# A change to a kernel

A Trainium2 kernel in raw Bass. Each change is traced through the code before it is run; then its result is given, and at the end why.

## The inputs

From the reference program:

~~~python
kernel_name = 'mk_seq_postln_d2_jaxref_r8_af72a7'
~~~

The reference program's inputs, by name, type and shape:

~~~text
L0_attn_x: float32 [2, 1024, 256]
L0_attn_Wq: float32 [256, 256]
L0_attn_bq: float32 [256]
L0_attn_Wk: float32 [256, 64]
L0_attn_bk: float32 [64]
L0_attn_Wv: float32 [256, 64]
L0_attn_bv: float32 [64]
L0_attn_Wo: float32 [256, 256]
L0_attn_bo: float32 [256]
L0_attn_alpha: float32 [16]
L0_ffn_weight: float32 [256, 256]
L0_ffn_bias: float32 [256]
L1_attn_Wq: float32 [256, 256]
L1_attn_bq: float32 [256]
L1_attn_Wk: float32 [256, 256]
L1_attn_bk: float32 [256]
L1_attn_Wv: float32 [256, 256]
L1_attn_bv: float32 [256]
L1_attn_Wo: float32 [256, 256]
L1_attn_bo: float32 [256]
L1_ffn_gate_w: float32 [8, 256]
L1_ffn_wg: float32 [8, 256, 128]
L1_ffn_wu: float32 [8, 256, 128]
L1_ffn_wd: float32 [8, 128, 256]
L1_ffn_sg: float32 [256, 256]
L1_ffn_su: float32 [256, 256]
L1_ffn_sd: float32 [256, 256]
~~~

## The kernel

This version passes the check below. Parts that the changes do not touch are left out, as marked.

~~~python
from contextlib import ExitStack
import numpy as np
import concourse.bass as bass
from concourse import mybir
F32 = mybir.dt.float32
BF16 = mybir.dt.bfloat16
I32 = mybir.dt.int32
U32 = mybir.dt.uint32
ACT = mybir.ActivationFunctionType
ALU = mybir.AluOpType
AX = mybir.AxisListType
P = 128
C = 256
T = 1024
NB = 2
TPB = T // P
CT = 4
CH = CT * P
NT = NB * TPB
NC = NT // CT
HEADS = 16
HD = 16
GH = 4
NG = HEADS // GH
NI = NB * NG
# ... lines 26 to 28 left out
KEYS_OF = {0: 1, 1: GH}
TILES = {0: 3, 1: 4}
# ... lines 31 to 33 left out
Q_PARTS = (0, 0, 0, 1, 1, 2)
K_PARTS = (0, 1, 2, 0, 1, 0)
NSLOT = len(Q_PARTS)
ROWS = NSLOT * HD
KDIM = ROWS + 3
NY = HEADS + NG
# ... lines 40 to 42 left out
class Count:
    def __init__(self, eng, sem, base=0):
        self.eng, self.sem, self.base, self.n = eng, sem, base, 0
# ... lines 46 to 48 left out
    def then(self, ins):
        self.inc(ins)
        self.eng.wait_ge(self.sem, FIRST + self.base + self.n)
def build(nc, a, out):
    ctx = ExitStack()
    with ctx:
        def sb(name, shape, dt=F32):
            return ctx.enter_context(nc.sbuf_tensor(name, shape, dt))
        def sem(name):
            return ctx.enter_context(nc.semaphore(name))
        ps = ctx.enter_context(nc.psum_tensor("ps", [P, 8, 512], F32))
# ... lines 60 to 68 left out
        vres = sb("vres", [P, NI, TPB, GH * HD])
        raw = sb("raw", [P, CH])
        vstat = sb("vstat", [P, 2, TPB, GH, 32])
# ... lines 72 to 79 left out
        b_v = sb("b_v0", [P, NG * HD])
# ... lines 81 to 83 left out
        alpha = sb("alpha", [P, NY])
        hsum = sb("hsum", [P, 12])
        hsumb = sb("hsumb", [P, 32], BF16)
        parity = sb("parity", [P, 2])
        stats = sb("stats", [P, 2, CT, 6])
# ... lines 89 to 94 stand in the diff
        norms = sb("norms", [P, NC])
        guard = sb("guard", [P, 4])
        flag = sb("flag", [P, 1], I32)
        tq = parts_mem[:, 0:6144].bitcast(BF16).rearrange("p (m t n) -> p m t n", m=3, t=2)
        tk = parts_mem[:, 6144:12288].bitcast(BF16).rearrange("p (m t n) -> p m t n", m=3, t=2)
        tk0 = parts_mem[:, 6144:9216].bitcast(BF16).rearrange("p (m t n) -> p m t n", m=3, t=1)
        spare = parts_mem[:, 9216:12288]
# ... lines 102 to 107 stand in the diff
        wd = parts_mem[:, 4096:6144].rearrange("p (e n) -> p e n", e=EXPERTS)
        sg = parts_mem[:, 6144:6656].rearrange("p (k n) -> p k n", k=2)
        su = parts_mem[:, 6656:7168].rearrange("p (k n) -> p k n", k=2)
        sd = parts_mem[:, 7168:7680].rearrange("p (k n) -> p k n", k=2)
        qT = ops_mem[:, 0:4096].bitcast(BF16).rearrange("p (b h n) -> p b h n", b=2, h=GH)
        kT = ops_mem[:, 4096:8192].bitcast(BF16).rearrange("p (b h n) -> p b h n", b=2, h=GH)
# ... lines 114 to 142 left out
        ysp = probs_mem[:, 5120:5360].bitcast(BF16).rearrange("p (b t n) -> p b t n", b=2, t=CT)
# ... lines 144 to 163 left out
        def loop_sem(name, by=FIRST):
# ... lines 165 to 167 left out
        def alone(eng):
            eng.sem_inc(s_alone, 1)
        def on(engine):
            def keep(f):
                programs[engine].append(f)
                return f
            return keep
# ... lines 175 to 200 left out
        def loaded(eng, group):
            eng.wait_ge(s_load[group], 16 * len(loads[group]))
        @on("sync")
        def _(sp):
            for group, copies in loads.items():
                for dst, src in copies:
                    sp.dma_start(dst, src).then_inc(s_load[group], 16)
# ... lines 208 to 215 left out
        class Norm:
# ... lines 217 to 220 left out
            def sum(self, banks, summed, c=None, w=None):
                c, w = self.c if c is None else c, self.w if w is None else w
                nc.vector.tensor_tensor(w, ps[:, banks:banks + 2, :].rearrange("p k (t n) -> p (k t) n", n=C),
                                        xres[:, bass.ds(c * CT, CT), :], ALU.add).then_inc(summed, 1)
# ... lines 225 to 256 left out
        def mxfp4(k, x, o, rows, buffers, between=None):
# ... lines 258 to 284 left out
        def chunks(eng, body):
# ... lines 286 to 297 left out
        def add_bias(m, layer, s_xb):
            nc.gpsimd.tensor_tensor(x_of(m), x_of(m), b_o[layer][:, None, :].to_broadcast([P, CT, C]),
                                    ALU.add).then_inc(s_xb, 1)
        def stage_y(pool, m, layer, s_proj, s_yst, s_xb):
            pool.wait_ge(s_proj, FIRST + m)
            alone(pool)
            nc.gpsimd.tensor_tensor(yst, y_of(m, 0), y_of(m, 1), ALU.add).then_inc(s_yst, 1)
# ... lines 305 to 312 left out
        class FirstChunk:
# ... lines 314 to 336 left out
            def sum(self, dve, m=0):
# ... lines 338 to 346 left out
                dve.sem_inc(self.s_proj, 1)
                dve.sem_inc(self.s_summed, 1)
            def norm(self, dve):
                self.of = Norm(dve, 0, self.s_dve_norm, first_w, 1)
                self.of.stats()
                dve.sem_inc(self.s_scale, 1)
# ... lines 353 to 355 left out
        class Gates:
# ... lines 357 to 367 left out
            def exp(self, act, m):
                act.wait_ge(self.s_shift, FIRST + m + 1)
                nc.scalar.activation(small[:, 2, 0:32], small[:, 1, 0:32], ACT.Exp).then_inc(self.s_soft, 1)
# ... lines 371 to 440 left out
            def first_xT(self, dve):
# ... lines 442 to 444 left out
                dve.sem_inc(self.s_xt_ps, 1)
                dve.wait_ge(self.s_half_xT, 2)
                dve.sem_inc(self.s_xT, 1)
                dve.wait_ge(self.s_unused, 1)
# ... lines 449 to 454 stand in the diff
        def decide(dve):
            nc.vector.tensor_reduce(guard[:, 0:1], alpha[:, 0:HEADS], AX.X, ALU.max, apply_absolute_value=True
# ... lines 457 to 459 left out
        def head():
            NTL = TILES[0]
            NU = NTL * NC
            s_yn = loop_sem("s_yn")
            s_a, s_a_read, s_rot, s_kept, s_sq = sem("s_a0"), sem("s_a_read"), sem("s_rot0"), sem("s_kept"), sem("s_sq0")
            s_n2, s_n2_read = sem("s_n2"), sem("s_n2_read")
            s_ysp, s_ynt, s_ynk = sem("s_ysp"), sem("s_ynt"), sem("s_ynk")
            s_bc, s_qn = sem("s_bc"), sem("s_qn")
# ... lines 468 to 470 left out
            A, R, S, N = 0, 2, 4, 7
            LATER = 7
            ORDER = [(m, n) for m in range(NC) for n in range(NTL + 1) if n < NTL or m < 2] + [(2, NTL), (3, NTL)]
            AT = {mn: o for o, mn in enumerate(ORDER)}
            def unit(u):
                return u // NTL, u % NTL
            def part(u, term):
                m, n = unit(u)
# ... lines 479 to 488 stand in the diff
                def room(m, n):
                    if AT[m, n] >= 2:
                        pe.wait_ge(s_a_read, AT[m, n] - 1)
                def projected(u):
                    m, n = unit(u)
                    room(m, n)
                    for kk in range(2):
                        last = nc.tensor.matmul(ps[:, A + AT[m, n] % 2, :], w0qkv[:, kk, n * P:(n + 1) * P],
                                                xT0[:, kk, m * CH:(m + 1) * CH], start=kk == 0, stop=kk == 1)
                    last.then_inc(s_a, 1)
                def values(m):
                    room(m, NTL)
                    for t in range(CT):
                        for kk in range(2):
                            last = nc.tensor.matmul(ps[:, A + AT[m, NTL] % 2, t * 64:(t + 1) * 64],
                                                    xT0[:, kk, m * CH + t * P:m * CH + (t + 1) * P],
                                                    w0qkv[:, kk, 3 * P:3 * P + 64], start=kk == 0, stop=kk == 1)
                    last.then_inc(s_a, 1)
# ... lines 507 to 511 left out
                def rotate(u):
                    pe.wait_ge(s_a_read, AT[unit(u)] + 1)
                    nc.tensor.matmul(ps[:, R + u % 2, :], perm[:, :], u_sin[:, u % 2, :], start=False, stop=True
                                     ).then_inc(s_rot, 1)
# ... lines 516 to 524 stand in the diff
                                                hsum[:, 0:8] if n < 2 else hsum[:, 8:12], start=True, stop=True)
# ... lines 526 to 532 stand in the diff
                                                   ysp[:, m % 2, t, :], identb[:, :])
                    last.then_inc(s_ynt, 1)
                def spread_factors(u):
                    m, n = unit(u)
                    pe.wait_ge(s_ynk, m + 1)
                    if u >= 3:
                        pe.wait_ge(s_rest, u - 2)
                    nc.tensor.matmul(ps[:, S + u % 3, :], spread[:, n, :], ynT[:, m % 2, :], start=True, stop=True
                                     ).then_inc(s_bc, 1)
                loaded(pe, "qkv")
                for u in range(NU):
# ... lines 544 to 555 left out
                    if u >= 2:
                        if u == 2:
                            loaded(pe, "head")
                        lengths(u - 2)
                    if u < 2 * NTL and u % NTL == NTL - 1:
                        values(u // NTL)
                rotate(NU - 1)
# ... lines 563 to 584 stand in the diff
                    nc.scalar.activation(sq0[:, u % 8, :], ps[:, R + u % 2, :], ACT.Square).then_inc(s_sq, 1)
                def keep_hi(u):
                    act.wait_ge(s_qn, u + 1)
                    nc.scalar.copy(part(u, 0), ps[:, S + u % 3, :]).then_inc(s_hi, 1)
# ... lines 589 to 594 stand in the diff
                        act.wait_ge(s_bc, NTL * (m - 1))
                    nc.scalar.copy(ynT[:, m % 2, :], turned_factors(m)).then_inc(s_ynk, 1)
                for u in range(NU):
                    if u >= LATER and (u - LATER) % NTL == 0:
                        keep_factors((u - LATER) // NTL)
                    if u >= 1:
                        keep(u - 1)
                    if u >= LATER:
                        keep_hi(u - LATER)
                    if u >= LATER + 1:
                        keep_mid(u - LATER - 1)
# ... lines 606 to 621 stand in the diff
                keep_mid(10)
                keep_mid(11)
                loaded(act, "late")
            @on("gpsimd")
            def _(pool):
                nc.gpsimd.memset(vstat[:, 0, :, :, HD:32], 1.0)
                nc.gpsimd.memset(vstat[:, 1, :, :, 0:HD], 1.0)
                nc.gpsimd.memset(rsum[:, :, :, :], 0.0)
                for u in range(NU):
# ... lines 631 to 636 stand in the diff
                def turned(u):
                    m, n = unit(u)
                    dve.wait_ge(s_a, AT[m, n] + 1)
                    dve.wait_ge(s_begun, u + 1)
                    for o, r in ((ps[:, R + u % 2, :], 0), (u_sin[:, u % 2, :], 1)):
                        last = vec.scalar_tensor_tensor(out=o, in0=ps[:, A + AT[m, n] % 2, :],
# ... lines 643 to 645 left out
                    last.then_inc(s_a_read, 1)
                def normalised(u):
                    dve.wait_ge(s_bc, u + 1)
                    dve.wait_ge(s_kept, u + 1)
                    vec.tensor_tensor(ps[:, S + u % 3, :], ps[:, S + u % 3, :], rot(u), ALU.mult).then_inc(s_qn, 1)
# ... lines 651 to 656 left out
                def values(m):
                    dve.wait_ge(s_a, AT[m, NTL] + 1)
                    dst = vres[:, m // 2 * NG:(m // 2 + 1) * NG, m % 2 * CT:(m % 2 + 1) * CT, 0:HD]
                    bias = b_v[:, :].rearrange("p (g n) -> p g n", g=NG)
                    bank = A + AT[m, NTL] % 2
                    for t in range(CT):
                        last = vec.tensor_tensor(dst[:, :, t, :],
# ... lines 664 to 679 stand in the diff
                    k = Count(dve, s_yn, m * YN_COUNT + YN_HALF)
# ... lines 681 to 695 stand in the diff
                for u in range(NU):
                    turned(u)
                    if u < 2 * NTL and u % NTL == NTL - 1:
                        if u < NTL:
                            loaded(dve, "head")
                            decide(dve)
                        values(u // NTL)
                    if u >= LATER:
# ... lines 704 to 727 stand in the diff
                less_hi(10)
# ... lines 729 to 735 stand in the diff
                yield
            return banks_free
# ... lines 738 to 749 left out
        class Operands:
            def __init__(self, layer):
                self.layer = layer
# ... lines 753 to 762 stand in the diff
                s = self.s_stacked[buf]
                sp.wait_ge(s_parts[self.layer], TILES[self.layer] * 2 * (b + 1))
                if i >= 2:
                    sp.wait_ge(self.s_scores, NEXP * (i - 1))
                for n in range(NSLOT):
                    for j in range(2):
                        sp.dma_start(qT[n * HD:n * HD + HD, buf, j::2, :],
                                     tq[32 * g + HD * j:32 * g + HD * j + HD, Q_PARTS[n], :, toks]).then_inc(s, 16)
                    if self.layer == 0:
                        sp.dma_start(kT[n * HD:n * HD + HD, buf, 0, :],
                                     tk0[32 * g:32 * g + HD, K_PARTS[n], 0, toks]).then_inc(s, 16)
                        continue
                    for j in range(2):
# ... lines 776 to 785 stand in the diff
            def no_shift(self, sp):
                for h in range(GH):
                    sp.dma_start(shiftT[32 * h:32 * h + 3, :, :],
# ... lines 789 to 797 stand in the diff
            if layer == 1:
                s_over, s_guard = sem("s_over"), sem("s_guard")
# ... lines 800 to 808 left out
            def fill(dve):
                vec = nc.vector
                dve.wait_ge(ops.s_zero, 16 * GH)
                for b in range(NB):
                    for h in range(GH):
# ... lines 814 to 821 left out
                        for r in range(NR):
                            g, t = r // TPB, r % TPB
                            dve.wait_ge(s_row, FIRST + n * NR + r + 1)
                            rows = ps[:, 2 * (r % 2):2 * (r % 2) + 2, :].rearrange("p b n -> p (b n)")
                            k.then(vec.tensor_tensor(masked, rows[:, P * t:P * t + P], tri[:, :], ALU.add))
                            o = smax[:, b * NG + g, t, h:h + 1]
                            if t == 0:
                                k.then(vec.tensor_reduce(o, masked, AX.X, ALU.max))
                                dve.sem_inc(s_read, 1)
                            else:
                                vec.tensor_reduce(rowmax[:, 0:1], masked, AX.X, ALU.max)
                                k.then(vec.tensor_reduce(rowmax[:, 1:2], rows[:, 0:P * t], AX.X, ALU.max))
                                dve.sem_inc(s_read, 1)
# ... lines 835 to 853 left out
            def _(dve):
                vec = nc.vector
                if layer == 1:
                    dve.wait_ge(s_over, 1)
                    vec.tensor_reduce(guard[0:1, 2:4], ps[0:1, 7, 0:P].rearrange("p (h n) -> p h n", h=2), AX.X, ALU.max
                                      ).then_inc(s_guard, 1)
                    dve.wait_ge(s_guard, 1)
                    vec.tensor_tensor(guard[0:1, 1:2], guard[0:1, 2:3], guard[0:1, 3:4], ALU.mult).then_inc(s_guard, 1)
                    dve.wait_ge(s_guard, 2)
                    vec.tensor_scalar(flag[0:1, :], guard[0:1, 1:2], (4.0 * BOUND) ** 2, None,
                                      ALU.is_gt).then_inc(s_flag[1], 1)
                dve.wait_ge(s_flag[layer], 1)
                large = dve.value_load(flag[0:1, 0:1], min_val=0, max_val=1)
                with dve.If(large > 0):
                    fill(dve)
                dve.sem_inc(ops.s_decided, 1)
            @on("tensor")
            def _(pe):
# ... lines 872 to 878 left out
                with pe.If(large["tensor"] > 0):
                    for b in range(NB):
                        for h in range(GH):
                            n = b * NSETS + h
                            pe.wait_ge(s_taken, FIRST + n + 1)
                            for r in range(NR):
                                g, t = r // TPB, r % TPB
                                w = P * (t + 1)
                                rows = slice(32 * g, 32 * g + 32)
# ... lines 888 to 896 left out
                    for i in range(NI):
                        pe.wait_ge(s_pad, FIRST + i + 1)
                        pe.wait_ge(s_kept, FIRST + i)
                        for t in range(TPB):
                            last = nc.tensor.transpose(ps[:, 4, :].bitcast(BF16)[:, t * P:(t + 1) * P],
                                                       pad[:, t, :, :].rearrange("p h n -> p (h n)"), identb[:, :])
                        last.then_inc(s_padT, 1)
# ... lines 904 to 910 stand in the diff
            s_av = sem(f"s_av{layer}")
            s_out_ps = sem(f"s_out_ps{layer}")
# ... lines 913 to 915 left out
            score_scale = 1.0 if layer == 0 else 0.25
            AV = 6
# ... lines 918 to 924 stand in the diff
                sp.wait_ge(ops.s_zero, 16 * GH)
# ... lines 926 to 936 stand in the diff
            def normalise(dve, i, c):
                buf = i % 2
# ... lines 939 to 941 left out
                sums = den[:, :].rearrange("p (j r) -> p j r", r=32)[:, :, HD * (1 - buf):HD * (1 - buf) + 1]
                k.then(nc.vector.reciprocal(rsum[:, buf, :, buf:buf + 1], sums))
                k.then(nc.vector.transpose(den[:, :].rearrange("p (j a r) -> p j a r", a=2, r=HD),
                                           rsum[:, buf, :, :, None].to_broadcast([P, CH // 32, 2, HD])))
                nc.vector.tensor_tensor(yT[:, i, c * CH:(c + 1) * CH], raw[:, :], den[:, :],
                                        ALU.mult).then_inc(s_y, 1)
# ... lines 948 to 956 stand in the diff
                    if layer == 0 and i == NI - 1:
# ... lines 958 to 964 stand in the diff
                        ahead.second_norm(dve, norm)
                    normalise(dve, i, 0)
# ... lines 967 to 1000 left out
            def _(pe):
                def scores(i, s):
                    c, kt = STEPS[s]
                    lo = CH - width(s)
                    buf = i % 2
# ... lines 1006 to 1017 left out
                def values_product(i, s):
                    c, kt = STEPS[s]
                    lo = P * max(kt - 4 * c, 0)
# ... lines 1021 to 1026 left out
                    for h in range(GH):
                        last = nc.tensor.matmul(ps[32 * h:32 * h + 32, AV, lo:CH],
                                                vstat[:, i % 2, kt, h if kh == GH else 0, :],
                                                probs[:, s % PRING, h, 0:CH - lo],
                                                start=kt == 0, stop=kt == 4 * c + 3)
                    if kt == 4 * c + 3:
                        last.then_inc(s_out_ps, 1)
                    else:
# ... lines 1035 to 1048 stand in the diff
                            ahead.beside(pe, i, s)
                        if gates and not more and s in FIRST_GATES:
# ... lines 1051 to 1063 left out
            def _(act):
                for i in range(NI):
                    for s, (c, kt) in enumerate(STEPS):
                        if layer == 1 and i == 0 and s == 0:
                            act.wait_ge(s_parts[1], TILES[1] * NC)
                            act.wait_ge(s_v, 2 * NC)
                        lo = P * max(kt - 4 * c, 0)
# ... lines 1071 to 1077 left out
                        for j in range(GH // TOGETHER[s]):
# ... lines 1079 to 1085 left out
                            else:
                                banks = banks[:, :, 0:CH - lo]
# ... lines 1088 to 1090 left out
            @on("gpsimd")
            def _(pool):
# ... lines 1093 to 1099 stand in the diff
                        pool.wait_ge(s_exp, i * NEXP + EXPS[s + 1])
                        alone(pool)
                        block_ = probs[:, s % PRING, :, 0:P]
                        nc.gpsimd.affine_select(out=block_, in_=block_, compare_op=ALU.is_ge, fill=0.0, base=0,
                                                pattern=[[0, GH], [1, P]], channel_multiplier=-1
                                                ).then_inc(s_mask, 1)
                        if layer == 0 and d == 3:
                            if i == 1:
                                loaded(pool, "x")
                                loaded(pool, "late")
                            if i in (1, 2, 3, 5):
# ... lines 1111 to 1117 stand in the diff
                                ahead.with_bias(pool, 0)
# ... lines 1119 to 1126 left out
                if layer == 1:
                    pool.wait_ge(first.s_half_y, NG)
                    nc.gpsimd.sem_inc(first.s_yst, 2)
            if finish:
                def stacked(sp):
                    for buf in range(2):
                        sp.wait_ge(ops.s_stacked[buf], 16 * sum(ops.count(i) for i in range(buf, NI, 2)))
# ... lines 1134 to 1139 left out
        class Ahead:
# ... lines 1141 to 1169 left out
            def stage(self, pool, m):
                dst = first_ysts[m] if m < 2 else yst
                nc.gpsimd.tensor_tensor(dst, y_of(m, 0), y_of(m, 1), ALU.add).then_inc(self.s_yst, 1)
# ... lines 1173 to 1218 left out
            def half_sum(self, dve, n, half, o, c):
                dve.wait_ge(self.s_half, 2 * n + half + 1)
                nc.vector.tensor_tensor(o[:, 2 * half:2 * half + 2, :], ps[:, 7, :].rearrange("p (t n) -> p t n", n=C),
                                        x_of(c)[:, 2 * half:2 * half + 2, :], ALU.add).then_inc(self.s_half_sum, 1)
            def sum(self, dve, m, half):
                dve.wait_ge(self.s_xb, m + 1)
                self.half_sum(dve, m, half, y_sums[m], m)
                if half:
                    dve.wait_ge(self.s_half_sum, 2 * m + 2)
                    dve.sem_inc(self.s_summed, 1)
# ... lines 1229 to 1245 left out
            def second_sum(self, dve):
# ... lines 1247 to 1252 left out
                dve.sem_inc(self.s_ffn_sum, 1)
# ... lines 1254 to 1263 left out
        def middle(ahead, bank_free, outputs_there):
            NTL = TILES[1]
# ... lines 1266 to 1270 left out
            s_a, s_turned, s_begun, s_rot = sem("s_a1"), sem("s_turned1"), sem("s_begun1"), sem("s_rot1")
# ... lines 1272 to 1275 left out
            YF, A, R, B = 0, 2, 4, 6
# ... lines 1277 to 1280 left out
            def _(pe):
# ... lines 1282 to 1308 left out
                def values(c, half):
                    pe.wait_ge(s_xT1, c + 1)
                    if c > 0:
                        pe.wait_ge(s_turned, NTL * c - 1 + half)
                    for t in range(2):
                        for kk in range(2):
                            last = nc.tensor.matmul(ps[:, A + half, t * C:(t + 1) * C],
                                                    xT1[:, kk, (2 * half + t) * P:(2 * half + t + 1) * P],
                                                    w1qkv[:, kk, 512:768], start=kk == 0, stop=kk == 1)
                    last.then_inc(s_vps, 1)
                def projected(c, n):
                    u = NTL * c + n
                    if n < 2:
                        pe.wait_ge(s_v, 2 * c + n + 1)
# ... lines 1323 to 1327 left out
                    last.then_inc(s_a, 1)
# ... lines 1329 to 1338 left out
                def lengths(c):
                    pe.wait_ge(s_sq, NTL * (c + 1))
# ... lines 1341 to 1383 left out
            def _(act):
                def turned_back(c):
# ... lines 1386 to 1388 left out
                    nc.scalar.copy(aT, ps[:, YF, :].bitcast(BF16).rearrange("p (k n) -> p k n", k=2)).then_inc(s_aT, 1)
# ... lines 1390 to 1395 left out
                def x_turned(c):
                    act.wait_ge(s_xt_ps, c + 1)
                    if c > 0:
                        act.wait_ge(s_a, NTL * c)
                    nc.scalar.copy(xT1, ps[:, B:B + 2, :]).then_inc(s_xT1, 1)
                def keep_values(c):
                    for half in range(2):
                        act.wait_ge(s_vps, 2 * c + half + 1)
                        t0 = c % 2 * CT + 2 * half
                        nc.scalar.copy(
                            vres[:, c // 2 * NG:(c // 2 + 1) * NG, t0:t0 + 2, :].rearrange("p g t n -> p t g n"),
                            ps[:, A + half, :].rearrange("p (t g n) -> p t g n", t=2, g=NG)).then_inc(s_v, 1)
                def keep_hi(c, n):
                    u = NTL * c + n
                    act.wait_ge(s_rot, u + 1)
                    nc.scalar.copy(part(c, n, 0), ps[:, R + u % 2, :]).then_inc(s_hi, 1)
                    if c > 0:
                        act.wait_ge(s_nps, c)
                    nc.scalar.activation(sq1[:, n, :], ps[:, R + u % 2, :], ACT.Square).then_inc(s_sq, 1)
                def keep_mid(c, n):
                    u = NTL * c + n
                    act.wait_ge(s_rest, u + 1)
                    nc.scalar.copy(part(c, n, 1), rest[:, u % 2, :]).then_inc(s_mid, 1)
# ... lines 1419 to 1441 left out
            def _(pool):
                def keep_lo(c, n):
                    u = NTL * c + n
                    pool.wait_ge(s_mid, u + 1)
                    nc.gpsimd.tensor_tensor(part(c, n, 2), rest[:, u % 2, :], part(c, n, 1), ALU.subtract
                                            ).then_inc(s_lo, 1)
                outputs_there(pool, 2)
                pool.wait_ge(ops[0].s_scores, NEXP * (NI - 1))
                ahead.stage(pool, 2)
                ahead.with_bias(pool, 1)
                outputs_there(pool, 3)
                for c in range(NC):
                    for n in range(NTL):
                        if c == 0 and n == 1:
                            pool.wait_ge(s_proj, 1)
                            ahead.stage(pool, 3)
                        keep_lo(c, n)
                    if c + 2 < NC:
                        ahead.with_bias(pool, c + 2)
            @on("vector")
            def _(dve):
                vec = nc.vector
                def rotated(c, n):
                    u = NTL * c + n
                    dve.wait_ge(s_a, u + 1)
# ... lines 1467 to 1483 left out
                def norms_of(c):
# ... lines 1485 to 1498 left out
                    dve.sem_inc(s_scale, 1)
# ... lines 1500 to 1519 left out
                vec.tensor_tensor(b_o[1][:, :], ps[:, YF, 0:C], b_o[1][:, :], ALU.add).then_inc(s_bo, 1)
# ... lines 1521 to 1540 left out
        def load_experts(heads_split):
            @on("sync")
            def _(sp):
                heads_split(sp)
                for dst, src in expert_weights["first"]:
                    sp.dma_start(dst, src).then_inc(s_exp_w, 16)
                for dst, src in expert_weights["second"]:
                    sp.dma_start(dst, src).then_inc(s_down_w, 16)
        def tail(first, gates_of, bank_free, outputs_there, layer=1):
# ... lines 1550 to 1559 left out
            def _(sp):
                o = out.rearrange("(t p) n -> p t n", p=P)
                with sp.Fori(0, NC - 1) as c:
                    sp.wait_ge(s_o, FIRST + c + 1)
                    sp.dma_start(o[:, bass.ds(c * CT, CT), :], obuf).then_inc(s_stored, 16)
                for half in range(2):
                    sp.wait_ge(s_o, FIRST + NC + half)
                    t = NT - CT + 2 * half
                    sp.dma_start(o[:, t:t + 2, :], obuf[:, 2 * half:2 * half + 2, :]).then_inc(s_stored, 16)
                sp.wait_ge(s_stored, 16 + 16 * (NC + 1))
            @on("gpsimd")
            def _(pool):
                outputs_there(pool)
                with pool.Fori(2, NC) as m:
                    stage_y(pool, m, layer, s_proj, s_yst, s_xb)
            @on("scalar")
            def _(act):
                def stage_x(m):
                    act.wait_ge(s_norm, FIRST + m + 1)
                    act.wait_ge(s_xt_ps, FIRST + m)
                    nc.scalar.copy(xs, x_of(m)).then_inc(s_xs, 1)
                def gates(m):
                    act.wait_ge(s_xt_ps, FIRST + m + 1)
                    nc.scalar.copy(xT, ps[:, 2:4, :]).then_inc(s_xT, 1)
                    gates_of.exp(act, m)
                def body(c, before, behind):
                    for e in range(NE):
                        act.wait_ge(s_gu, FIRST + NE * c + e + 1)
                        act.wait_ge(s_mul, FIRST + NE * c + e - 1)
                        nc.scalar.activation(silu[:, e % 2, :], ps[:, 4 + 2 * (e % 2), :], ACT.Silu
                                             ).then_inc(s_silu, 1)
                        if e == (0 if before else 1):
                            act.wait_ge(s_cwt, FIRST + c + 1)
                            nc.scalar.copy(cwT, ps[0:32, 3, 0:256].bitcast(BF16)).then_inc(s_cwT, 1)
                        if behind and e == 8:
                            stage_x(c + 1)
                    if behind:
                        gates(c + 1)
                chunks(act, body)
            @on("tensor")
            def _(pe):
# ... lines 1601 to 1666 left out
            def _(dve):
                vec = nc.vector
                def expert(c, e):
# ... lines 1670 to 1676 left out
                    if e < EXPERTS:
                        dve.wait_ge(s_sel, FIRST + EXPERTS * c + e + 1)
                        vec.tensor_tensor(hT[:, e, :], hT[:, e, :], ps[:, 2 + e % 2, :], ALU.mult).then_inc(s_h, 1)
                    else:
                        dve.sem_inc(s_h, 1)
# ... lines 1682 to 1714 left out
                for half in range(2):
                    tiles = range(2 * half, 2 * half + 2)
                    dve.wait_ge(s_last, half + 1)
                    vec.tensor_tensor(w_end[:, 2 * half:2 * half + 2, :], ps[:, half, :].rearrange("p (t n) -> p t n", n=C),
                                      xres[:, NT - CT + 2 * half:NT - CT + 2 * half + 2, :], ALU.add
                                      ).then_inc(s_last_sum, 1)
                    dve.wait_ge(s_last_sum, half + 1)
                    end = Norm(dve, NC - 1 + half, s_dve_end, w_end, 1, 1, tiles)
                    end.stats()
                    dve.wait_ge(s_stored, 16 * NC)
# ... lines 1725 to 1730 stand in the diff
        banks_free, buffer_free = middle(ahead, *last_item)
        @on("sync")
# ... lines 1733 to 1738 stand in the diff
        last_item = attention(1, ops[1], first, banks_free, buffer_free, gates, load_experts)
        tail(first, gates, *last_item)
        def start(pool):
            for s, by in starts:
                pool.sem_inc(s, by)
# ... lines 1744 to 1766 left out
    return np.ascontiguousarray(np.stack([np.cos(f), np.sin(f)], axis=1).astype(np.float32))
# ... lines 1768 to 1835 left out
~~~

## The check

Each version is built for the chip and then run in the instruction-level simulator with its race detector on. The run must end, and the outputs must be finite and agree with the reference within bounds. A version can fail by a data race, a semaphore race, a deadlock, NaN or inf, wrong values, a read of memory that it has not written, or a refusal by the build. The simulator fills memory that was never written with NaN and refuses most reads of bytes that still belong to an earlier tile. The race detector takes semaphore waits and drains, with what follows from them, as order. Queue order serves between TensorE's matmuls and transposes, except in the row-tile case below; on another engine it does not order a compute instruction's write after an earlier compute instruction's read, whatever the distance. It also counts as data races, when nothing orders them, two engines on one PSUM bank and 32-partition quadrant, reads included; two matmuls from different row tiles of one tiling mode into one bank and quadrant; and two Pool instructions in which different Q7 cores both read or both write the same 16 partitions, the cores being counted from each operand's start partition. A wait on an engine's compute instruction covers its earlier compute instructions. Most reads of SBUF or PSUM bytes last written under another tensor's name are refused, padding included.

## Change 1, to the kernel above

~~~diff
--- before.py
+++ after.py
@@ -89,6 +89,7 @@
         mean_vars = sb("mean_vars", [P, 2, CT, 2])
         norm_small = sb("norm_small", [P, 4, 2, CT])
         small = sb("small", [P, 6, 80])
+        small_mem = small[:, :, :].rearrange("p m n -> p (m n)")
         blk = sb("blk", [P, 4, 32])
         gatew = sb("gatew", [P, 2, EXPERTS])
         iota8 = sb("iota8", [P, EXPERTS])
@@ -102,6 +103,7 @@
         quant1 = spare[:, 0:1024].rearrange("p (t n) -> p t n", t=CT)
         quant2 = spare[:, 1024:2048].rearrange("p (t n) -> p t n", t=CT)
         w4a = spare[:, 2048:2304].bitcast(BF16).rearrange("p (t n) -> p t n", t=2)
+        more = spare[:, 2816:2976]
         w4raw = spare[:, 2304:2816].rearrange("p (k n) -> p k n", k=2)
         wg = parts_mem[:, 0:2048].rearrange("p (k n) -> p k n", k=2)
         wu = parts_mem[:, 2048:4096].rearrange("p (k n) -> p k n", k=2)
@@ -449,6 +451,7 @@
                 self.shift(dve, 0, 7)
         s_parts = [sem(f"s_parts{layer}") for layer in range(2)]
         s_v, s_bo = sem("s_v1"), sem("s_bo")
+        s_v0 = sem("s_v0")
         YN_COUNT, YN_HALF = 18, 11
         large = {}
         s_longest, s_flag = ([sem(f"{name}{layer}") for layer in range(2)] for name in ("s_longest", "s_flag"))
@@ -479,10 +482,10 @@
                 t, i = (tq, n) if n < 2 else (tk0, 0)
                 return t[:, term, i, m * CH:(m + 1) * CH]
             def turned_factors(m):
-                return ps[0:3 * NY, S + NTL * m % 3, 0:CH // 2].bitcast(BF16)
+                return ps[0:3 * NY, S if m < NC - 1 else N, 0:CH // 2].bitcast(BF16)
             def rot(u):
-                b, j = u // (NU // 2), u % (NU // 2)
-                o = 2048 * b + 512 * j if j < 4 else 4096 + 2048 * b + 512 * (j - 4)
+                j = u % 8
+                o = 2048 + 512 * j if j < 4 else 6144 + 512 * (j - 4)
                 return ops_mem[:, o:o + 512]
             @on("tensor")
             def _(pe):
@@ -516,9 +519,11 @@
                 def lengths(u):
                     m, n = unit(u)
                     pe.wait_ge(s_sq, u + 1)
-                    if n == 0 and m > 0:
+                    if n == 0 and 0 < m < NC - 1:
                         pe.wait_ge(s_n2_read, m)
                     lo, w = (8 * n, 8) if n < 2 else (HEADS, NG)
+                    if m == NC - 1:
+                        lo += CT * NY
                     for t in range(CT):
                         last = nc.tensor.matmul(ps[:, N, t * NY + lo:t * NY + lo + w],
                                                 sq0[:, u % 8, t * P:(t + 1) * P],
@@ -526,7 +531,7 @@
                     last.then_inc(s_n2, 1)
                 def factors(m):
                     pe.wait_ge(s_ysp, m + 1)
-                    if m > 0:
+                    if 0 < m < NC - 1:
                         pe.wait_ge(s_rest, NTL * m - 2)
                     for t in range(CT):
                         last = nc.tensor.transpose(turned_factors(m)[:, t * P:(t + 1) * P],
@@ -563,22 +568,21 @@
                 lengths(NU - 2)
                 spread_factors(5)
                 lengths(NU - 1)
-                factors(2)
-                spread_factors(6)
-                spread_factors(7)
                 values(2)
-                spread_factors(8)
                 values(3)
                 pe.wait_ge(s_flag[0], 1)
                 large["tensor"] = pe.value_load(flag[0:1, 0:1], min_val=0, max_val=1)
+                factors(2)
                 factors(3)
-                for u in range(9, NU):
+                for u in range(6, NU):
                     spread_factors(u)
                 loaded(pe, "late")
             @on("scalar")
             def _(act):
                 def keep(u):
                     act.wait_ge(s_rot, u + 1)
+                    if u >= 8:
+                        act.wait_ge(s_qn, u - 7)
                     nc.scalar.copy(rot(u), ps[:, R + u % 2, :]).then_inc(s_kept, 1)
                     if u >= 8:
                         act.wait_ge(s_n2, u - 7)
@@ -589,6 +593,11 @@
                 def keep_mid(u):
                     act.wait_ge(s_rest, u + 1)
                     nc.scalar.copy(part(u, 1), rest0[:, u % 4, :]).then_inc(s_mid, 1)
+                def keep_values(m):
+                    act.wait_ge(s_a, AT[m, NTL] + 1)
+                    nc.scalar.copy(vres[:, NG:2 * NG, m % 2 * CT:(m % 2 + 1) * CT, 0:HD].rearrange("p g t d -> p t g d"),
+                                   ps[:, A + AT[m, NTL] % 2, 0:CT * 64].rearrange("p (t g d) -> p t g d", t=CT, g=NG)
+                                   ).then_inc(s_v0, 1)
                 def keep_factors(m):
                     act.wait_ge(s_ynt, m + 1)
                     if m >= 2:
@@ -606,16 +615,18 @@
                 keep(NU - 1)
                 keep_hi(5)
                 keep_mid(4)
+                keep_mid(5)
+                keep_values(2)
+                keep_values(3)
                 keep_factors(2)
-                keep_mid(5)
+                keep_factors(3)
                 keep_hi(6)
                 keep_hi(7)
                 keep_mid(6)
                 keep_hi(8)
-                keep_factors(3)
                 keep_mid(7)
+                keep_hi(9)
                 keep_mid(8)
-                keep_hi(9)
                 keep_hi(10)
                 keep_mid(9)
                 keep_hi(11)
@@ -631,6 +642,12 @@
                     pool.wait_ge(s_mid, u + 1)
                     nc.gpsimd.tensor_tensor(part(u, 2), rest0[:, u % 4, :], part(u, 1), ALU.subtract
                                             ).then_inc(s_lo, 1)
+                pool.wait_ge(s_v0, 2)
+                loaded(pool, "head")
+                for t in range(TPB):
+                    v = vres[:, NG:2 * NG, t, 0:HD]
+                    last = nc.gpsimd.tensor_tensor(v, v, b_v[:, :].rearrange("p (g n) -> p g n", g=NG), ALU.add)
+                last.then_inc(s_v0, 1)
             @on("vector")
             def _(dve):
                 vec = nc.vector
@@ -664,16 +681,18 @@
                                                  ps[:, bank, t * 64:(t + 1) * 64].rearrange("p (g n) -> p g n", g=NG),
                                                  bias, ALU.add)
                     last.then_inc(s_a_read, 1)
-                def factors(m, half):
-                    f, y, t, r = (small[:, n, 0:CT * NY] for n in range(4))
-                    y3 = y.rearrange("p (t n) -> p t n", t=CT)
-                    r3 = r.rearrange("p (t n) -> p t n", t=CT)
+                def factors(m, half, chunks=1):
+                    tiles = chunks * CT
+                    f, y, t = (small_mem[:, 160 * n:160 * n + tiles * NY] for n in range(3))
+                    r = more[:, 0:tiles * NY]
+                    y3 = y.rearrange("p (t n) -> p t n", t=tiles)
+                    r3 = r.rearrange("p (t n) -> p t n", t=tiles)
                     if half == 0:
                         k = Count(dve, s_yn, m * YN_COUNT)
-                        dve.wait_ge(s_n2, NTL * (m + 1))
+                        dve.wait_ge(s_n2, NTL * (m + chunks))
                         alone(dve)
-                        k.then(vec.tensor_scalar(f, ps[:, N, 0:CT * NY], 1e-30, None, ALU.max))
-                        dve.sem_inc(s_n2_read, 1)
+                        k.then(vec.tensor_scalar(f, ps[:, N, 0:tiles * NY], 1e-30, None, ALU.max))
+                        dve.sem_inc(s_n2_read, chunks)
                         rsqrt(k, y, f, t)
                         assert k.n == YN_HALF, k.n
                         return
@@ -681,15 +700,15 @@
                     k.then(vec.tensor_tensor(f, f, y, ALU.mult))
                     k.then(vec.tensor_scalar(f, f, 1e-6, None, ALU.add))
                     k.then(vec.reciprocal(y, f))
-                    k.then(vec.tensor_tensor(y3, y3, alpha[:, None, :].to_broadcast([P, CT, NY]), ALU.mult))
+                    k.then(vec.tensor_tensor(y3, y3, alpha[:, None, :].to_broadcast([P, tiles, NY]), ALU.mult))
                     if m >= 2:
-                        dve.wait_ge(s_ynt, m - 1)
-                    yp = ysp[:, m % 2, :, :]
+                        dve.wait_ge(s_ynt, m)
+                    yp = ysp[:, m % 2, :, :] if chunks == 1 else ysp[:, :, :, :].rearrange("p b t n -> p (b t) n")
                     k.then(vec.tensor_copy(yp[:, :, 0:NY], y3))
                     k.then(vec.tensor_tensor(r3, y3, yp[:, :, 0:NY], ALU.subtract))
                     k.then(vec.tensor_copy(yp[:, :, NY:2 * NY], r3))
                     vec.tensor_tensor(yp[:, :, 2 * NY:3 * NY], r3, yp[:, :, NY:2 * NY], ALU.subtract
-                                      ).then_inc(s_ysp, 1)
+                                      ).then_inc(s_ysp, chunks)
                     assert k.n == YN_COUNT - YN_HALF, k.n
                 loaded(dve, "qkv")
                 loaded(dve, "rope")
@@ -704,24 +723,22 @@
                         normalised(u - LATER)
                     if u >= LATER + 1:
                         less_hi(u - LATER - 1)
-                    if u % NTL == 1 and u > NTL:
+                    if u % NTL == 1 and u > NTL and u < 3 * NTL:
                         factors(u // NTL - 1, 0)
-                    if u % NTL == 2 and u > NTL:
+                    if u % NTL == 2 and u > NTL and u < 3 * NTL:
                         factors(u // NTL - 1, 1)
                 normalised(5)
                 less_hi(4)
                 less_hi(5)
-                factors(3, 0)
+                factors(2, 0, 2)
+                factors(2, 1, 2)
                 normalised(6)
                 normalised(7)
                 less_hi(6)
-                factors(3, 1)
                 normalised(8)
                 less_hi(7)
-                values(2)
-                values(3)
+                normalised(9)
                 less_hi(8)
-                normalised(9)
                 normalised(10)
                 less_hi(9)
                 normalised(11)
@@ -729,7 +746,8 @@
                 less_hi(11)
                 loaded(dve, "late")
             def banks_free(pe):
-                pe.wait_ge(s_a_read, len(ORDER))
+                pe.wait_ge(s_a_read, len(ORDER) - 2)
+                pe.wait_ge(s_v0, 2)
                 pe.wait_ge(s_sq, NU)
                 yield
                 pe.wait_ge(s_rest, NU)
@@ -753,10 +771,32 @@
                 self.kh = KEYS_OF[layer]
                 self.s_stacked = [sem(f"s_stacked{layer}_{buf}") for buf in range(2)]
                 self.s_shifted = sem(f"s_shifted{layer}")
+                if layer == 0:
+                    self.s_early = sem("s_early")
                 self.s_zero, self.s_decided = sem(f"s_zero{layer}"), sem(f"s_decided{layer}")
                 self.s_scores = sem(f"s_scores{layer}")
             def count(self, i):
+                if self.layer == 0 and i == 0:
+                    return 3 * NSLOT
                 return 2 * NSLOT + (NSLOT if self.layer == 0 else 2 * NSLOT) + (2 if i < 2 else GH)
+            def stack_first(self, sp):
+                s = self.s_stacked[0]
+                self.rows(sp, 0, self.s_early)
+                for m in range(2):
+                    toks = slice(m * CH, (m + 1) * CH)
+                    sp.wait_ge(s_parts[0], TILES[0] * (m + 1))
+                    for n in range(NSLOT):
+                        for j in range(2):
+                            sp.dma_start(qT[n * HD:n * HD + HD, 0, j::2, toks],
+                                         tq[HD * j:HD * j + HD, Q_PARTS[n], :, toks]
+                                         ).then_inc((self.s_early, s)[m], 16)
+                        sp.dma_start(kT[n * HD:n * HD + HD, 0, 0, toks], tk0[0:HD, K_PARTS[n], 0, toks]
+                                     ).then_inc((self.s_early, s)[m], 16)
+            def rows(self, sp, buf, s):
+                sp.dma_start(qT[ROWS:KDIM, buf, :, :], a["zeros"][:, 0:GH * T].rearrange("r (h n) -> r h n", h=GH)
+                             ).then_inc(s, 16)
+                sp.dma_start(kT[ROWS:KDIM, buf, :, :], a["ones"].rearrange("r (h n) -> r h n", h=GH)
+                             ).then_inc(s, 16)
             def stack(self, sp, i):
                 b, g, buf = i // NG, i % NG, i % 2
                 toks = slice(b * T, (b + 1) * T)
@@ -776,10 +816,7 @@
                         sp.dma_start(kT[n * HD:n * HD + HD, buf, j::2, :],
                                      tk[32 * g + HD * j:32 * g + HD * j + HD, K_PARTS[n], :, toks]).then_inc(s, 16)
                 if i < 2:
-                    sp.dma_start(qT[ROWS:KDIM, buf, :, :], a["zeros"][:, 0:GH * T].rearrange("r (h n) -> r h n", h=GH)
-                                 ).then_inc(s, 16)
-                    sp.dma_start(kT[ROWS:KDIM, buf, :, :], a["ones"].rearrange("r (h n) -> r h n", h=GH)
-                                 ).then_inc(s, 16)
+                    self.rows(sp, buf, s)
                 else:
                     for h in range(GH):
                         sp.dma_start(qT[ROWS:KDIM, buf, h, :], shiftT[32 * h:32 * h + 3, i, :]).then_inc(s, 16)
@@ -789,9 +826,13 @@
                                  a["zeros"].rearrange("r (i n) -> r i n", i=NI)).then_inc(self.s_zero, 16)
             def shift(self, dve, i):
                 dve.wait_ge(self.s_stacked[i], 16 * self.count(i))
+                if i == 0 and self.layer == 0:
+                    self.early(dve)
                 for h in range(GH):
                     last = nc.vector.tensor_copy(qT[ROWS:KDIM, i, h, :], shiftT[32 * h:32 * h + 3, i, :])
                 last.then_inc(self.s_shifted, 1)
+            def early(self, eng):
+                eng.wait_ge(self.s_early, 16 * (3 * NSLOT + 2))
             def there(self, pe, i):
                 pe.wait_ge(self.s_stacked[i % 2], 16 * sum(self.count(n) for n in range(i % 2, i + 1, 2)))
         def maxima(layer, ops):
@@ -904,7 +945,6 @@
                     pe.wait_ge(ops.s_shifted, 2)
         def attention(layer, ops, first, banks_free, buffer_free, gates=None, finish=None, ahead=None):
             kh = KEYS_OF[layer]
-            s_vstat = sem(f"s_vstat{layer}")
             s_scores = ops.s_scores
             s_exp = sem(f"s_exp{layer}")
             s_mask = sem(f"s_mask{layer}")
@@ -918,7 +958,10 @@
             @on("sync")
             def _(sp):
                 buffer_free(sp)
-                ops.stack(sp, 0)
+                if layer == 0:
+                    ops.stack_first(sp)
+                else:
+                    ops.stack(sp, 0)
                 sp.wait_ge(s_parts[layer], TILES[layer] * NC)
                 ops.stack(sp, 1)
                 ops.no_shift(sp)
@@ -926,11 +969,6 @@
                 sp.wait_ge(ops.s_decided, 1)
                 for i in range(2, NI):
                     ops.stack(sp, i)
-            def values(dve, i):
-                buf = i % 2
-                nc.vector.tensor_copy(vstat[:, buf, :, 0:kh, HD * buf:HD * buf + HD],
-                                      vres[:, i, :, 0:kh * HD].rearrange("p t (n d) -> p t n d", d=HD)
-                                      ).then_inc(s_vstat, 1)
             def take(dve, i, c):
                 dve.wait_ge(s_out_ps, 2 * i + c + 1)
                 nc.vector.tensor_copy(raw[:, :], ps[:, AV, :]).then_inc(s_taken, 1)
@@ -948,9 +986,6 @@
                 dve.wait_ge(s_y, 2 * i + c + 1)
             @on("vector")
             def _(dve):
-                if layer == 1:
-                    dve.wait_ge(s_v, 2 * NC)
-                values(dve, 0)
                 for i in range(NI):
                     if layer == 1 and i == NI - 2:
                         first.sum(dve)
@@ -958,7 +993,7 @@
                         norm = ahead.second_sum(dve)
                     take(dve, i, 0)
                     if i + 1 < NI:
-                        values(dve, i + 1)
+                        values(dve, layer, i + 1)
                     if i == 0:
                         dve.wait_ge(ops.s_zero, 16 * GH)
                     if layer == 0 and i == NI - 1:
@@ -1035,14 +1070,19 @@
                         last.then_inc(s_av, 1)
                 free = banks_free(pe)
                 next(free)
-                ops.there(pe, 0)
+                if layer == 0:
+                    ops.early(pe)
+                else:
+                    ops.there(pe, 0)
                 scores(0, 0)
                 next(free)
                 scores(0, 1)
                 for i in range(NI):
                     more = i + 1 < NI
-                    pe.wait_ge(s_vstat, i + 1)
+                    pe.wait_ge(s_vstat[layer], i + 1)
                     for s in range(LAG, NS):
+                        if layer == 0 and i == 0 and s == 4:
+                            ops.there(pe, 0)
                         scores(i, s)
                         values_product(i, s - LAG)
                         if layer == 0:
@@ -1093,7 +1133,7 @@
                 for i in range(NI):
                     if layer == 1 and i == NI - 2:
                         pool.wait_ge(s_y, NI)
-                        pool.wait_ge(s_vstat, NI // 2)
+                        pool.wait_ge(s_vstat[layer], NI // 2)
                         for g in range(NG // 2):
                             first.stage(g, 0)
                     for d, s in enumerate(DIAG):
@@ -1111,7 +1151,7 @@
                                 ahead.add_bias((1, 2, 3, 5).index(i))
                             if i == NI // 2:
                                 pool.wait_ge(s_y, NI)
-                                pool.wait_ge(s_vstat, NI // 2)
+                                pool.wait_ge(s_vstat[layer], NI // 2)
                                 ahead.stage(pool, 0)
                                 ahead.stage(pool, 1)
                             if i == NI - 2:
@@ -1725,6 +1765,21 @@
                     end.apply(obuf).then_inc(s_o, 1)
         banks_free = head()
         ops = [Operands(layer) for layer in range(2)]
+        s_vstat = [sem(f"s_vstat{layer}") for layer in range(2)]
+        def values(dve, layer, i):
+            buf, kh = i % 2, KEYS_OF[layer]
+            if i == NI // 2:
+                dve.wait_ge(*((s_v0, 3) if layer == 0 else (s_v, 2 * NC)))
+            nc.vector.tensor_copy(vstat[:, buf, :, 0:kh, HD * buf:HD * buf + HD],
+                                  vres[:, i, :, 0:kh * HD].rearrange("p t (n d) -> p t n d", d=HD)
+                                  ).then_inc(s_vstat[layer], 1)
+        def first_values(layer):
+            @on("vector")
+            def _(dve):
+                if layer == 1:
+                    dve.wait_ge(s_v, NC)
+                values(dve, layer, 0)
+        first_values(0)
         maxima(0, ops[0])
         ahead = Ahead()
         last_item = attention(0, ops[0], None, banks_free, lambda sp: None, ahead=ahead)
@@ -1733,6 +1788,7 @@
         def _(sp):
             sp.wait_ge(ahead.s_proj, 2)
             sp.dma_start(wo[:, :, :], a["wo1"].rearrange("g p n -> p g n")).then_inc(s_wo1, 16)
+        first_values(1)
         maxima(1, ops[1])
         gates = Gates()
         first = FirstChunk(1)
~~~

### Trace

1. Hunks in order.
- `small_mem` flattens `small` to 480 columns. `more` names `spare[:, 2816:2976]`. `s_v0` is new.
- `turned_factors(3)` goes to bank N=7. `rot` becomes a ring of eight slots in `ops_mem`.
- `lengths` puts chunk 3 at columns 80..159 of bank 7 and waits only for `0 < m < NC - 1`. `factors` on PE loses its wait for m=3.
- The PE tail is reordered. `keep` waits on `s_qn`. ACT gains `keep_values`, and its tail is reordered.
- Pool adds `b_v` to items 4..7 of `vres`.
- DVE `factors` takes `chunks`; chunks 2 and 3 are done together. `values(2)` and `values(3)` leave DVE.
- `banks_free` waits 14 and `s_v0` 2.
- `Operands` gets `s_early`, `stack_first`, `rows`, `early`. The attention SP and PE programs use them.
- `values` and `s_vstat` move out of `attention`; `first_values` runs before each `maxima`.

2. Sizes. NY=20, CT*NY=80, two chunks 160. `160 * n` for n=0..2 ends at 480 = 6*80. `more` sits after `w4raw` (2304:2816) and ends at 2976 < 3072. `tk0` ends at 9216, where `spare` begins. Other tenants of `spare` or of `small` rows 4 and 5 during the head would be in left-out lines.

3. The `rot` ring. Slots 0..3 are 2048..4095 and 4..7 are 6144..8191: exactly buffer 1 of `qT` and `kT`. Does u=8 overwrite u=0 too early? `keep(8)` waits `s_qn` 1, `normalised(0)`, the printed reader. `keep(11)` waits 4. Can that wait lock? `keep(8)` is at ACT trip 9; `normalised(0)` is at DVE trip 7 and needs `s_bc` 1, hence `keep_factors(0)`, which stands at ACT trip 7 before `keep(6)`. `keep(11)` needs `normalised(3)` at DVE trip 10, which needs `keep_factors(1)` at ACT trip 10. No cycle in the printed lines; PE lines 544-555 are left out. Columns 7168..8191 were not in the old `rot`; no printed line uses them in the head.

4. Bank 7. `lengths(6)` waits `s_n2_read` 2, given by chunks 0 and 1 of DVE `factors`. `lengths(9)` onward do not wait, but DVE's next read of bank 7 is behind `dve.wait_ge(s_n2, NTL * (m + chunks))` = 12, all of `lengths`. So no PE write meets that read. Columns: m=2 writes t*20+lo, m=3 adds 80, so 0..159 are all written. Every matmul there has `start=True`, which clears bits and not data, as the Trainium skill says of PSUM, so chunk 2's values stay.
Then `factors(3)` transposes into bank 7 after `s_ysp` 4, which follows the DVE read by `k.then`. ACT reads it after `s_ynt` 4.

5. DVE `factors(2, ., 2)`. `s_yn` base is 36 after two chunks, half 47; calls now are m=0,1,2, so the bases agree. `ysp` as `(b t)` puts chunk 2 in b=0 and chunk 3 in b=1, which are m%2. Both halves are rewritten, and `s_ynt` 2 says both earlier transposes have read them. `r` in `more` is last read by an instruction carrying only `s_ysp`; the next writer comes after later `s_yn` waits on DVE, which cover it. `then_inc(s_ysp, chunks)` adds 2. The skill's constraint list gives compute semaphores steps of 1, while `sem_inc(first.s_yst, 2)` stands in the passing code. That one is a sequencer instruction, so a small doubt about a builder refusal stays; no printed line shows one.

6. The tail, for deadlock. PE: `lengths(10)`, `spread_factors(5)`, `lengths(11)`, `values(2)`, `values(3)`, flag, `factors(2)`, `factors(3)`, spreads 6..11.
- `values(2)` has AT=14 and waits `s_a_read` 13; `values(3)` waits 14. Increments are twelve `turned` and two `values`: 14. It is reached, and `len(ORDER) - 2` = 14 agrees.
- ACT `keep_hi(5)`, `keep_mid(4)`, `keep_mid(5)` need `less_hi(5)`, before DVE's combined factors. `keep_values` needs `s_a` 15 and 16, after `lengths(11)`, which needs `keep(11)`, already issued.
- `keep_factors(2)` needs `s_ynt` 3 and `s_bc` 3; `keep_factors(3)` needs 4 and 6, and spread 5 is earlier.
- spread 9 needs `s_rest` 7, `less_hi(6)`, which needs `keep_hi(6)`. `keep_hi(9)` stands after `keep_mid(7)`, which needs `less_hi(7)`, which needs `keep_hi(7)`. `less_hi(9)` needs `keep_hi(9)`, ahead of `keep_mid(8)`, which needs only `less_hi(8)`. `normalised(11)` needs spread 11, `s_rest` 9. The chain ends.

7. Bank 4. `factors(2)` waits `s_rest` 4, so `less_hi(3)` has left bank 4. Spread 6 rewrites it after `s_ynk` 3, ACT's read. ACT reads bank 4 while PE transposes into bank 7: different banks.

8. `keep_values`. Bank 0 for m=2, bank 1 for m=3; PE writes bank 1 while ACT may read bank 0. DVE's last reads there lie behind `room`. The output view p t g d has three free dims, as `keep_values` of `middle` has. Pool waits `s_v0` 2, then `loaded(pool, "head")` for `b_v`, and adds in place on SBUF, eight disjoint tiles from partition 0. The third `s_v0` increment is on the last; `values` at i=4 waits 3, and items 0..3 come from DVE. Can the waits at 2 be met by Pool's increment? Pool itself waits for 2 first, so no. PE reuses banks 0 and 1 after `s_v0` 2.

9. `stack_first`. `s_early` receives 2 row copies plus 6*3 = 18, and `early` waits 16*20. `s_stacked[0]` receives 18, as `count(0)` says. For m=0 the wait is `s_parts[0]` 3, for m=1 6; with tiles in order these are chunks 0 and 1. Destination [16, 2, 512] matches source [16, 2, 512]. Buffer 0 is 0..2047 and 4096..6143, clear of the new `rot`. `rows` is issued with no wait: a head-time tenant of buffer 0 would race, but none is printed; left-out lines 114-142 might hold one.
PE waits `early` before `scores(0, 0)` and `there` at s=4. With c=0 having key tiles 0..3, steps 0..3 touch tokens below 512. STEPS and LAG are left out; `take(dve, i, 0)` coming first fits that order. `stack(2)` refills buffer 0 after `s_scores` NEXP, hence after both PE waits, so its increments on `s_stacked[0]` cannot meet PE's first wait. `shift` waits both before touching rows 96..98.

10. `first_values`. Layer 0 copies `vres` item 0, written by DVE trips 2 and 5, with later `s_yn` waits covering them. Layer 1 waits `s_v` 4: chunks 0 and 1, two increments each, which fill items 0..3. At i=4 it waits 8. `vstat` slices are disjoint from Pool's ones. `s_vstat` is an index list everywhere it is printed, and `values` and `more` are not rebound at build scope in printed lines; `more` in the PE program is local.

11. Weighing. No fault is established. The riskiest new access is the early `stack_first` writing buffer 0 while the head still runs; the `rot` offsets 2048 and 6144, with `s_parts[0]` 3 and 6, close it. Remaining doubt lies with hidden tenants of `ops_mem`, `spare` and `small`, and with the step of 2. The forecast is a pass.

Verdict before the run: it passes the check (chance of passing: 74 in 100).

### Result

The version passed the check.

## Why change 1 passed

A near version failed with a semaphore race:

~~~text
SemaphoreRace: PE (I-11878) waits for semaphore $139 s_stacked0_0 >= 32, which can be met by SP (I-81) (incremented it to 16), SP (I-82) (incremented it to 32) and also by SP (I-119) (incremented it to 304), SP (I-120) (incremented it to 320): on hardware the wait may pass after either.
~~~

From that version to this one:

~~~diff
--- before.py
+++ after.py
@@ -777,8 +777,10 @@
                 self.s_scores = sem(f"s_scores{layer}")
             def count(self, i):
+                if self.layer == 0 and i == 0:
+                    return 3 * NSLOT
                 return 2 * NSLOT + (NSLOT if self.layer == 0 else 2 * NSLOT) + (2 if i < 2 else GH)
             def stack_first(self, sp):
                 s = self.s_stacked[0]
-                self.rows(sp, 0)
+                self.rows(sp, 0, self.s_early)
                 for m in range(2):
                     toks = slice(m * CH, (m + 1) * CH)
@@ -791,6 +793,5 @@
                         sp.dma_start(kT[n * HD:n * HD + HD, 0, 0, toks], tk0[0:HD, K_PARTS[n], 0, toks]
                                      ).then_inc((self.s_early, s)[m], 16)
-            def rows(self, sp, buf):
-                s = self.s_stacked[buf]
+            def rows(self, sp, buf, s):
                 sp.dma_start(qT[ROWS:KDIM, buf, :, :], a["zeros"][:, 0:GH * T].rearrange("r (h n) -> r h n", h=GH)
                              ).then_inc(s, 16)
@@ -816,5 +817,5 @@
                                      tk[32 * g + HD * j:32 * g + HD * j + HD, K_PARTS[n], :, toks]).then_inc(s, 16)
                 if i < 2:
-                    self.rows(sp, buf)
+                    self.rows(sp, buf, s)
                 else:
                     for h in range(GH):
@@ -832,5 +833,5 @@
                 last.then_inc(self.s_shifted, 1)
             def early(self, eng):
-                eng.wait_ge(self.s_early, 16 * 3 * NSLOT)
+                eng.wait_ge(self.s_early, 16 * (3 * NSLOT + 2))
             def there(self, pe, i):
                 pe.wait_ge(self.s_stacked[i % 2], 16 * sum(self.count(n) for n in range(i % 2, i + 1, 2)))
@@ -1072,5 +1073,4 @@
                 if layer == 0:
                     ops.early(pe)
-                    pe.wait_ge(ops.s_stacked[0], 16 * 2)
                 else:
                     ops.there(pe, 0)
~~~

The place where it could most easily have broken is the split of buffer 0's first stack over two semaphores. For the DMA increments here, every one that a wait does not count must be ordered after that wait or after the increments it counts, and it is.

`s_early` gets 2 row copies and 18 chunk-0 copies. `early` waits `16 * (3 * NSLOT + 2)` = 320 = 16·20. `s_stacked[0]` gets 18 chunk-1 copies, and `return 3 * NSLOT` makes `there(pe, 0)` wait 288. `stack(2)` adds more only after `sp.wait_ge(self.s_scores, NEXP * (i - 1))`.

The near version called `self.rows(sp, 0)`, so the row copies shared `s_stacked[0]` with the chunk-1 copies. PE then waited `pe.wait_ge(ops.s_stacked[0], 16 * 2)`. The message names that wait: I-81 and I-82 bring it to 16 and 32, while I-119 and I-120, the 19th and 20th increments (304 and 320), could also meet it.

The deciding rule is in the message, and the Trainium skill's DMA page supports it: with DMAs in flight on one semaphore, a later one's engine completions can fill the count. A partial count of copies with no order between them does not say which copies landed.

The trace in hindsight. The forecast was right. Step 9 decided it. Its counts hold: 2 + 18 = 20 on `s_early`, 18 on `s_stacked[0]`, and `stack(2)` behind `s_scores` NEXP. It did not say why a wait that leaves out unordered copies would fail; the near run shows that.



The result settles, for build and simulator, step 5's doubt about `then_inc(s_ysp, chunks)` adding 2, and the hidden tenants of `spare` and `small` (step 2), of columns 7168..8191 (step 3) and of buffer 0 (step 9). A chip run of the step of 2: not run. Steps 2, 3 and 9 rested partly on left-out lines, STEPS and LAG among them.

To carry over. When a DMA stack is split so that a consumer can start early, list every copy on each semaphore and check that every increment a wait does not count is ordered after the wait or after the increments it counts. Copies needed earlier belong on their own semaphore, not under a partial count of a shared one, unless the other copies are so ordered.
